# Layer-norm tail redivided between GpSimd and VectorE, with single-buffered split weights

A Trainium2 kernel in raw Bass, reviewed for correctness before it was run.

## The reference

~~~python
import numpy as np
import jax
import jax.numpy as jnp
def _softmax(x, axis=-1):
    return jax.nn.softmax(x, axis=axis)
def _gelu(x):
    return jax.nn.gelu(x, approximate=True)
def _silu(x):
    return jax.nn.silu(x)
def _sigmoid(x):
    return jax.nn.sigmoid(x)
def _layernorm(x, axis=-1, eps=1e-05):
    m = jnp.mean(x, axis=axis, keepdims=True)
    v = jnp.var(x, axis=axis, keepdims=True)
    return (x - m) / jnp.sqrt(v + eps)
def _scatter_add(tgt, idx, src, axis=0):
    return tgt.at[idx].add(src)
def _segment_sum(src, seg, n):
    return jax.ops.segment_sum(src, seg, n)
kernel_name = 'mk_adj_resnorm_d1_adj_r2_e16536'
def setup_inputs(seed: int=0):
    np.random.seed(seed)
    _w = jnp.asarray
    def _rec_inputs():
        import jax
        import jax.numpy as jnp
        _gk = jax.random.key(seed)
        x = -0.0002928 + 1 * jax.random.normal(jax.random.fold_in(_gk, 1), (2048, 256), jnp.float32)
        _a = jax.random.bernoulli(jax.random.fold_in(_gk, 2), 0.00390625, (2048, 2048))
        _a = jnp.logical_or(_a, jnp.swapaxes(_a, -1, -2))
        _a = jnp.logical_or(_a, jnp.eye(2048, dtype=bool))
        _af = _a.astype(jnp.float32)
        adj = _af
        return (x, adj)
    x, adj = _rec_inputs()
    def _L0_gnn_setup():
        import jax, jax.numpy as jnp
        import numpy as np
        N = 4096
        D = 256
        L = 2
        NEG_SLOPE = 0.01
        def _gat_layer(x, W, adj):
            proj = x @ W
            Wh, Ws = jnp.split(proj, 2, axis=-1)
            scores = Wh @ Ws.T
            a = jax.nn.softmax(scores, axis=-1) * adj
            out = a @ Wh
            out = out + x
            return jax.nn.leaky_relu(out, NEG_SLOPE)
        key = jax.random.key(seed)
        k1, k2, k3 = jax.random.split(key, 3)
        inputs = jax.random.normal(k1, (N, D), dtype=jnp.float32)
        adj = jax.random.randint(k2, (N, N), 0, 2).astype(jnp.float32)
        W_stack = jax.random.normal(k3, (L, D, 2 * D), dtype=jnp.float32) * (1.0 / np.sqrt(D))
        return {'inputs': inputs, 'adj': adj, 'W_stack': W_stack}
    _L0_gnn_all = _L0_gnn_setup()
    _L0_gnn_in = {k: v for k, v in _L0_gnn_all.items() if k in ('W_stack',)}
    del _L0_gnn_all
    return {'x': x, 'adj': adj, 'L0_gnn_W_stack': _L0_gnn_in['W_stack']}
def reference(x, adj, L0_gnn_W_stack):
    import jax
    import jax.numpy as jnp
    def _L0_gnn_ref(inputs, adj, W_stack):
        import jax, jax.numpy as jnp
        import numpy as np
        N = 4096
        D = 256
        L = 2
        NEG_SLOPE = 0.01
        def _gat_layer(x, W, adj):
            proj = x @ W
            Wh, Ws = jnp.split(proj, 2, axis=-1)
            scores = Wh @ Ws.T
            a = jax.nn.softmax(scores, axis=-1) * adj
            out = a @ Wh
            out = out + x
            return jax.nn.leaky_relu(out, NEG_SLOPE)
        x = inputs
        for l in range(W_stack.shape[0]):
            x = _gat_layer(x, W_stack[l], adj)
        return x
    x = _layernorm(x + _L0_gnn_ref(x, adj, L0_gnn_W_stack), axis=-1)
    return x
_drawn_inputs = setup_inputs
def setup_inputs(seed=0):
    import zlib
    import numpy as np
    out = dict(_drawn_inputs(seed))
    spreads = {}
    factors = {}
    for name, (base, spread) in spreads.items():
        noise = np.random.default_rng([zlib.crc32(name.encode()), seed]).standard_normal(out[name].shape)
        drawn = base * np.exp(spread * noise) if base else spread * noise
        out[name] = jnp.asarray(drawn.astype(out[name].dtype))
    for name, factor in factors.items():
        out[name] = (out[name] * factor).astype(out[name].dtype)
    return out
~~~

## The kernel before

This version passed the check below.

~~~python
from contextlib import ExitStack
import concourse.bass as bass
from concourse import mybir
F32 = mybir.dt.float32
F32R = mybir.dt.float32r
ALU = mybir.AluOpType
ACT = mybir.ActivationFunctionType
AX_X = mybir.AxisListType.X
P = 128
BANK = 512
NEG_SLOPE = 0.01
EPS = 1e-05
def gat_resnorm_kernel(nc: bass.Bass, x: bass.AP, adj: bass.AP, W: bass.AP, out: bass.AP):
    N, D = x.shape
    L = W.shape[0]
    T = N // P
    K = D // P
    C = N // BANK
    Q = C
    JB = BANK // P
    TP_BANKS = 3
    BANK_OF_GROUP = [q % TP_BANKS for q in range(Q)]
    assert K == 2 and C == 4 and T % 2 == 0 and T >= 8 and 2 * D == BANK
    x_dram = x.rearrange("(t p) d -> t p d", p=P)
    adj_dram = adj.rearrange("(t p) n -> t p n", p=P)
    out_dram = out.rearrange("(t p) d -> t p d", p=P)
    w_dram = W.rearrange("l (k p) c -> l p k c", p=P)
    with ExitStack() as ctx:
        def sb(name, shape, dt=F32):
            return ctx.enter_context(nc.sbuf_tensor(name, shape, dt))
        def sem(name):
            return ctx.enter_context(nc.semaphore(name))
        scores = ctx.enter_context(nc.psum_tensor("scores", [P, C, BANK], F32))
        tp = ctx.enter_context(nc.psum_tensor("tp", [P, TP_BANKS, BANK], F32))
        pv = ctx.enter_context(nc.psum_tensor("pv", [P, BANK], F32))
        ident = sb("ident", [P, P])
        w_raw = sb("w_raw", [P, K, 2 * D])
        w_hi = sb("w_hi", [P, L, K, 2 * D], F32R)
        w_lo = sb("w_lo", [P, L, K, 2 * D], F32R)
        x_all = sb("x_all", [P, L, T, D])
        x_stage = sb("x_stage", [P, 2, D])
        xT_hi = sb("xT_hi", [P, 2, K, P], F32R)
        xT_lo = sb("xT_lo", [P, 2, K, P], F32R)
        proj = sb("proj", [P, 2, 2 * D])
        wh = sb("wh", [P, T, 2 * D], F32R)
        whT = sb("whT", [P, T, K, P])
        whT_hi = sb("whT_hi", [P, 2, K, P], F32R)
        whT_lo = sb("whT_lo", [P, 2, K, P], F32R)
        wsT_hi = sb("wsT_hi", [P, K, N], F32R)
        wsT_lo = sb("wsT_lo", [P, K, N], F32R)
        adj_sb = sb("adj_sb", [P, 2, N])
        probs = sb("probs", [P, 2, N])
        probsT_hi = sb("probsT_hi", [P, Q, BANK], F32R)
        probsT_lo = sb("probsT_lo", [P, Q, BANK], F32R)
        bank_max = sb("bank_max", [P, 2, C])
        neg_max = sb("neg_max", [P, 2])
        row_sum = sb("row_sum", [P, 2])
        inv_sum = sb("inv_sum", [P, 2])
        pv_lo = sb("pv_lo", [P, 2, D])
        pv_res = sb("pv_res", [P, 2, D])
        pv_sum = sb("pv_sum", [P, 2, D])
        x_last = sb("x_last", [P, 2, D])
        resid = sb("resid", [P, 2, D])
        stats = sb("stats", [P, 2, nc.vector.BN_STATS_DIM])
        mean_var = sb("mean_var", [P, 2, 2])
        var_eps = sb("var_eps", [P, 2])
        inv_std = sb("inv_std", [P, 2])
        minus_half = sb("minus_half", [P, 1])
        normed = sb("normed", [P, 2, D])
        w_loaded = sem("w_loaded")
        x_loaded = [sem("x_loaded0"), sem("x_loaded1")]
        adj_loaded = [sem("adj_loaded0"), sem("adj_loaded1")]
        out_stored = [sem("out_stored0"), sem("out_stored1")]
        consts_ready = sem("consts_ready")
        w_hi_ready = sem("w_hi_ready")
        w_split = sem("w_split")
        x_staged = sem("x_staged")
        xT_ready = sem("xT_ready")
        xT_hi_ready = sem("xT_hi_ready")
        xT_split = sem("xT_split")
        proj_ready = sem("proj_ready")
        proj_copied = sem("proj_copied")
        wh_hi_ready = sem("wh_hi_ready")
        wh_split = sem("wh_split")
        wT_ready = sem("wT_ready")
        wsT_hi_ready = sem("wsT_hi_ready")
        wT_split = sem("wT_split")
        whT_hi_ready = sem("whT_hi_ready")
        whT_split = sem("whT_split")
        scores_ready = sem("scores_ready")
        bank_max_ready = sem("bank_max_ready")
        neg_max_ready = sem("neg_max_ready")
        probs_ready = sem("probs_ready")
        inv_sum_ready = sem("inv_sum_ready")
        masked = sem("masked")
        probsT_ready = sem("probsT_ready")
        probsT_hi_ready = sem("probsT_hi_ready")
        probsT_split = sem("probsT_split")
        pv_ready = sem("pv_ready")
        pv_lo_ready = sem("pv_lo_ready")
        pv_res_ready = sem("pv_res_ready")
        pv_sum_ready = sem("pv_sum_ready")
        x_next_ready = sem("x_next_ready")
        resid_ready = sem("resid_ready")
        stats_ready = sem("stats_ready")
        mean_var_ready = sem("mean_var_ready")
        var_eps_ready = sem("var_eps_ready")
        inv_std_ready = sem("inv_std_ready")
        normed_ready = sem("normed_ready")
        block = ctx.enter_context(nc.Block())
        @block.sync
        def _(sp):
            def load_x(t, b):
                sp.dma_start(x_all[:, 0, t, :], x_dram[t]).then_inc(x_loaded[b], 16)
            def load_adj(t, b):
                sp.dma_start(adj_sb[:, b, :], adj_dram[t]).then_inc(adj_loaded[b], 16)
            def store_out(t, b):
                sp.wait_ge(normed_ready, t + 1)
                sp.dma_start(out_dram[t], normed[:, b, :]).then_inc(out_stored[b], 16)
            load_x(0, 0)
            load_x(1, 1)
            with sp.Fori(1, T // 2) as u:
                for b in range(2):
                    sp.wait_ge(x_staged, 2 * u + b - 1)
                    load_x(2 * u + b, b)
            load_adj(0, 0)
            load_adj(1, 1)
            with sp.Fori(1, T // 2) as u:
                for b in range(2):
                    sp.wait_ge(masked, C * (2 * u + b - 1))
                    load_adj(2 * u + b, b)
            for b in range(2):
                sp.wait_ge(masked, C * (T + b - 1))
                load_adj(b, b)
            for b in range(2):
                sp.wait_ge(masked, C * (T + b + 1))
                load_adj(2 + b, b)
            with sp.Fori(2, T // 2) as u:
                for b in range(2):
                    sp.wait_ge(masked, C * (T + 2 * u + b - 1))
                    load_adj(2 * u + b, b)
                    store_out(2 * u + b - 4, b)
            for t in range(T - 4, T):
                store_out(t, t % 2)
            for b in range(2):
                sp.wait_ge(out_stored[b], 16 * (T // 2))
        @block.gpsimd
        def _(pool):
            nc.gpsimd.memset(ident[:], 0.0).then_inc(consts_ready, 1)
            pool.wait_ge(consts_ready, 1)
            nc.gpsimd.affine_select(out=ident[:], in_=ident[:], compare_op=ALU.not_equal, fill=1.0,
                                    base=0, pattern=[[-1, P]], channel_multiplier=1).then_inc(consts_ready, 1)
            nc.gpsimd.memset(minus_half[:], -0.5).then_inc(consts_ready, 1)
            def stage_x(l, t, b, reuse):
                g = l * T + t
                if l == 0:
                    pool.wait_ge(x_loaded[b], 16 * ((t - b) // 2 + 1) if isinstance(t, int) else 8 * (t - b) + 16)
                else:
                    pool.wait_ge(x_next_ready, t + 1)
                if reuse:
                    pool.wait_ge(xT_ready, g - 1)
                nc.gpsimd.tensor_copy(x_stage[:, b, :], x_all[:, l, t, :]).then_inc(x_staged, 1)
            def add_x(l, t, b):
                g = l * T + t
                pool.wait_ge(pv_lo_ready, g + 1)
                nc.gpsimd.tensor_tensor(pv_res[:, b, :], pv_lo[:, b, :], x_all[:, l, t, :],
                                        ALU.add).then_inc(pv_res_ready, 1)
            def add_resid(t, b, reuse):
                pool.wait_ge(x_next_ready, T * (L - 1) + t + 1)
                if reuse:
                    pool.wait_ge(normed_ready, t - 1)
                nc.gpsimd.tensor_tensor(resid[:, b, :], x_last[:, b, :], x_all[:, 0, t, :],
                                        ALU.add).then_inc(resid_ready, 1)
            def normalise(t, b, reuse):
                pool.wait_ge(mean_var_ready, t + 1)
                nc.gpsimd.tensor_scalar(var_eps[:, b:b + 1], mean_var[:, b, 1:2], EPS, None,
                                        ALU.add).then_inc(var_eps_ready, 1)
                pool.wait_ge(var_eps_ready, t + 1)
                nc.gpsimd.tensor_tensor(inv_std[:, b:b + 1], var_eps[:, b:b + 1], minus_half[:],
                                        ALU.pow).then_inc(inv_std_ready, 1)
                pool.wait_ge(inv_std_ready, t + 1)
                if reuse:
                    pool.wait_ge(out_stored[b], 8 * (t - b))
                nc.gpsimd.tensor_scalar(normed[:, b, :], resid[:, b, :], mean_var[:, b, 0:1],
                                        inv_std[:, b:b + 1], ALU.subtract, ALU.mult).then_inc(normed_ready, 1)
            for l in range(L):
                last = l == L - 1
                stage_x(l, 0, 0, l > 0)
                stage_x(l, 1, 1, l > 0)
                with pool.Fori(1, T // 2) as u:
                    for b in range(2):
                        stage_x(l, 2 * u + b, b, True)
                if not last:
                    with pool.Fori(0, T // 2) as u:
                        for b in range(2):
                            add_x(l, 2 * u + b, b)
                else:
                    add_x(l, 0, 0)
                    add_resid(0, 0, False)
                    add_x(l, 1, 1)
                    add_resid(1, 1, False)
                    normalise(0, 0, False)
                    add_x(l, 2, 0)
                    add_resid(2, 0, True)
                    normalise(1, 1, False)
                    add_x(l, 3, 1)
                    add_resid(3, 1, True)
                    normalise(2, 0, True)
                    with pool.Fori(2, T // 2) as u:
                        for b in range(2):
                            add_x(l, 2 * u + b, b)
                            add_resid(2 * u + b, b, True)
                            normalise(2 * u + b - 1, 1 - b, True)
                    normalise(T - 1, 1, True)
        @block.scalar
        def _(act):
            for l in range(L):
                if l > 0:
                    act.wait_ge(w_split, l)
                act.dma_start(w_raw[:], w_dram[l]).then_inc(w_loaded, 16)
                if l == 0:
                    continue
            def proj_evac(l, t, b, reuse, tail):
                g = l * T + t
                act.wait_ge(proj_ready, g + 1)
                if reuse:
                    act.wait_ge(wT_ready, g - 1)
                    act.wait_ge(wh_split, g - 1)
                nc.scalar.copy(proj[:, b, :], scores[:, b, :]).then_inc(proj_copied, 1)
            def xT_evac(l, t, b, reuse):
                g = l * T + t
                act.wait_ge(xT_ready, g + 1)
                if reuse:
                    act.wait_ge(proj_ready, g - 1)
                nc.scalar.copy(xT_hi[:, b, :, :], tp[:, b, 0:D].rearrange("p (k i) -> p k i", k=K)
                               ).then_inc(xT_hi_ready, 1)
            def wT_evac(l, t, b):
                g = l * T + t
                act.wait_ge(wT_ready, g + 1)
                nc.scalar.copy(wsT_hi[:, :, bass.ts(t, P)],
                               scores[:, 2 + b, D:2 * D].rearrange("p (k i) -> p k i", k=K)
                               ).then_inc(wsT_hi_ready, 1)
            def scale_pv_lo(l, t, b):
                g = l * T + t
                act.wait_ge(pv_ready, g + 1)
                act.wait_ge(inv_sum_ready, g + 1)
                nc.scalar.activation(pv_lo[:, b, :], pv[:, D:2 * D], ACT.Copy,
                                     scale=inv_sum[:, b:b + 1]).then_inc(pv_lo_ready, 1)
            def probsT_round(l, t, q):
                act.wait_ge(probsT_ready, Q * (l * T + t) + q + 1)
                nc.scalar.copy(probsT_hi[:, q, :], tp[:, BANK_OF_GROUP[q], :]).then_inc(probsT_hi_ready, 1)
            def exponentials(l, t, b):
                g = l * T + t
                act.wait_ge(neg_max_ready, g + 1)
                nc.scalar.activation(probs[:, b, :], scores[:, :, :].rearrange("p c n -> p (c n)"), ACT.Exp,
                                     bias=neg_max[:, b:b + 1], accum_out=row_sum[:, b:b + 1]
                                     ).then_inc(probs_ready, 1)
            for l in range(L):
                again = l > 0
                xT_evac(l, 0, 0, again)
                xT_evac(l, 1, 1, again)
                proj_evac(l, 0, 0, again, False)
                xT_evac(l, 2, 0, True)
                proj_evac(l, 1, 1, again, False)
                wT_evac(l, 0, 0)
                with act.Fori(1, T // 2 - 1) as u:
                    for b in range(2):
                        xT_evac(l, 2 * u + b + 1, 1 - b, True)
                        proj_evac(l, 2 * u + b, b, True, False)
                        wT_evac(l, 2 * u + b - 1, 1 - b)
                xT_evac(l, T - 1, 1, True)
                proj_evac(l, T - 2, 0, True, False)
                wT_evac(l, T - 3, 1)
                proj_evac(l, T - 1, 1, True, False)
                wT_evac(l, T - 2, 0)
                wT_evac(l, T - 1, 1)
                exponentials(l, 0, 0)
                for q in range(Q):
                    probsT_round(l, 0, q)
                exponentials(l, 1, 1)
                with act.Fori(1, T // 2) as u:
                    for b in range(2):
                        s = 2 * u + b
                        scale_pv_lo(l, s - 2, b)
                        for q in range(Q):
                            probsT_round(l, s - 1, q)
                        exponentials(l, s, b)
                scale_pv_lo(l, T - 2, 0)
                for q in range(Q):
                    probsT_round(l, T - 1, q)
                scale_pv_lo(l, T - 1, 1)
        @block.vector
        def _(dve):
            def split_w(l):
                dve.wait_ge(w_loaded, 16 * (l + 1))
                nc.vector.tensor_copy(w_hi[:, l, :, :], w_raw[:]).then_inc(w_hi_ready, 1)
                dve.wait_ge(w_hi_ready, l + 1)
                nc.vector.tensor_tensor(w_lo[:, l, :, :], w_raw[:], w_hi[:, l, :, :].bitcast(F32),
                                        ALU.subtract).then_inc(w_split, 1)
            def xT_rest(l, t, b):
                g = l * T + t
                dve.wait_ge(xT_hi_ready, g + 1)
                nc.vector.tensor_tensor(xT_lo[:, b, :, :], tp[:, b, 0:D].rearrange("p (k i) -> p k i", k=K),
                                        xT_hi[:, b, :, :].bitcast(F32), ALU.subtract).then_inc(xT_split, 1)
            def split_wh(l, t, b):
                g = l * T + t
                dve.wait_ge(proj_copied, g + 1)
                nc.vector.tensor_copy(wh[:, t, 0:D], proj[:, b, 0:D]).then_inc(wh_hi_ready, 1)
                dve.wait_ge(wh_hi_ready, g + 1)
                nc.vector.tensor_tensor(wh[:, t, D:2 * D], proj[:, b, 0:D], wh[:, t, 0:D].bitcast(F32),
                                        ALU.subtract).then_inc(wh_split, 1)
            def wT_rest(l, t, b):
                g = l * T + t
                dve.wait_ge(wsT_hi_ready, g + 1)
                halves = scores[:, 2 + b, :].rearrange("p (h k i) -> p h k i", h=2, k=K)
                nc.vector.tensor_copy(whT[:, t, :, :], halves[:, 0])
                nc.vector.tensor_tensor(wsT_lo[:, :, bass.ts(t, P)], halves[:, 1],
                                        wsT_hi[:, :, bass.ts(t, P)].bitcast(F32),
                                        ALU.subtract).then_inc(wT_split, 1)
            def split_whT(l, t, b, reuse):
                g = l * T + t
                if reuse:
                    dve.wait_ge(scores_ready, C * (g - 1))
                nc.vector.tensor_copy(whT_hi[:, b, :, :], whT[:, t, :, :]).then_inc(whT_hi_ready, 1)
                dve.wait_ge(whT_hi_ready, g + 1)
                nc.vector.tensor_tensor(whT_lo[:, b, :, :], whT[:, t, :, :], whT_hi[:, b, :, :].bitcast(F32),
                                        ALU.subtract).then_inc(whT_split, 1)
            def maximum(l, t, b, c):
                dve.wait_ge(scores_ready, C * (l * T + t) + c + 1)
                nc.vector.tensor_reduce(bank_max[:, b, c:c + 1], scores[:, c, :], AX_X,
                                        ALU.max).then_inc(bank_max_ready, 1)
            def negate_max(l, t, b):
                dve.wait_ge(bank_max_ready, C * (l * T + t + 1))
                nc.vector.tensor_reduce(neg_max[:, b:b + 1], bank_max[:, b, :], AX_X, ALU.max,
                                        negate=True).then_inc(neg_max_ready, 1)
            def mask(l, t, b):
                g = l * T + t
                dve.wait_ge(probs_ready, g + 1)
                dve.wait_ge(adj_loaded[b], 8 * (g - b) + 16)
                for c in range(C):
                    cols = slice(c * BANK, (c + 1) * BANK)
                    nc.vector.tensor_tensor(probs[:, b, cols], probs[:, b, cols], adj_sb[:, b, cols],
                                            ALU.mult).then_inc(masked, 1)
                nc.vector.reciprocal(inv_sum[:, b:b + 1], row_sum[:, b:b + 1]).then_inc(inv_sum_ready, 1)
            def probsT_rest(l, t, q):
                dve.wait_ge(probsT_hi_ready, Q * (l * T + t) + q + 1)
                nc.vector.tensor_tensor(probsT_lo[:, q, :], tp[:, BANK_OF_GROUP[q], :],
                                        probsT_hi[:, q, :].bitcast(F32), ALU.subtract
                                        ).then_inc(probsT_split, 1)
            def epilogue(l, t, b, reuse):
                g = l * T + t
                dve.wait_ge(pv_res_ready, g + 1)
                nc.vector.scalar_tensor_tensor(out=pv_sum[:, b, :], in0=pv[:, 0:D], scalar=inv_sum[:, b:b + 1],
                                               in1=pv_res[:, b, :], op0=ALU.mult, op1=ALU.add
                                               ).then_inc(pv_sum_ready, 1)
                dve.wait_ge(pv_sum_ready, g + 1)
                if l < L - 1:
                    dst = x_all[:, l + 1, t, :]
                else:
                    dst = x_last[:, b, :]
                    if reuse:
                        dve.wait_ge(resid_ready, t - 1)
                nc.vector.scalar_tensor_tensor(out=dst, in0=pv_sum[:, b, :], scalar=NEG_SLOPE,
                                               in1=pv_sum[:, b, :], op0=ALU.mult, op1=ALU.max
                                               ).then_inc(x_next_ready, 1)
            def statistics(t, b):
                dve.wait_ge(resid_ready, t + 1)
                nc.vector.bn_stats(stats[:, b, :], resid[:, b, :]).then_inc(stats_ready, 1)
                dve.wait_ge(stats_ready, t + 1)
                nc.vector.bn_aggr(mean_var[:, b, :], stats[:, b, :]).then_inc(mean_var_ready, 1)
            def step(l, s, b, scoring=True, finish=True, norm=True, split=True, reuse=True):
                mask(l, s - 1, 1 - b)
                if finish:
                    epilogue(l, s - 2, b, reuse)
                if split:
                    split_whT(l, s + 1, 1 - b, True)
                if scoring:
                    for c in range(C - 1):
                        maximum(l, s, b, c)
                probsT_rest(l, s - 1, 0)
                probsT_rest(l, s - 1, 1)
                if scoring:
                    maximum(l, s, b, C - 1)
                    negate_max(l, s, b)
                if norm and l == L - 1:
                    statistics(s - 2, b)
                for q in range(2, Q):
                    probsT_rest(l, s - 1, q)
            split_w(0)
            for l in range(L):
                xT_rest(l, 0, 0)
                if l == 0:
                    for later in range(1, L):
                        split_w(later)
                xT_rest(l, 1, 1)
                split_wh(l, 0, 0)
                xT_rest(l, 2, 0)
                split_wh(l, 1, 1)
                wT_rest(l, 0, 0)
                with dve.Fori(1, T // 2 - 1) as u:
                    for b in range(2):
                        xT_rest(l, 2 * u + b + 1, 1 - b)
                        split_wh(l, 2 * u + b, b)
                        wT_rest(l, 2 * u + b - 1, 1 - b)
                xT_rest(l, T - 1, 1)
                split_wh(l, T - 2, 0)
                wT_rest(l, T - 3, 1)
                split_whT(l, 0, 0, l > 0)
                split_whT(l, 1, 1, l > 0)
                split_wh(l, T - 1, 1)
                wT_rest(l, T - 2, 0)
                wT_rest(l, T - 1, 1)
                for c in range(C):
                    maximum(l, 0, 0, c)
                negate_max(l, 0, 0)
                step(l, 1, 1, finish=False, norm=False)
                step(l, 2, 0, reuse=False)
                step(l, 3, 1, reuse=False)
                with dve.Fori(2, T // 2 - 1) as u:
                    for b in range(2):
                        step(l, 2 * u + b, b)
                step(l, T - 2, 0)
                step(l, T - 1, 1, split=False)
                step(l, T, 0, scoring=False, split=False)
                epilogue(l, T - 1, 1, True)
                if l == L - 1:
                    statistics(T - 1, 1)
        @block.tensor
        def _(pe):
            def transpose_x(l, t, b, reuse):
                g = l * T + t
                pe.wait_ge(x_staged, g + 1)
                if reuse:
                    pe.wait_ge(xT_split, g - 1)
                for k in range(K):
                    mm = nc.tensor.transpose(tp[:, b, k * P:(k + 1) * P], x_stage[:, b, k * P:(k + 1) * P],
                                             ident[:])
                mm.then_inc(xT_ready, 1)
            def project(l, t, b, reuse):
                g = l * T + t
                pe.wait_ge(xT_split, g + 1)
                if reuse:
                    pe.wait_ge(proj_copied, g - 1)
                for k in range(K):
                    nc.tensor.matmul(scores[:, b, :], xT_hi[:, b, k, :], w_hi[:, l, k, :],
                                     start=(k == 0), stop=False)
                    nc.tensor.matmul(scores[:, b, :], xT_hi[:, b, k, :], w_lo[:, l, k, :],
                                     start=False, stop=False)
                    mm = nc.tensor.matmul(scores[:, b, :], xT_lo[:, b, k, :], w_hi[:, l, k, :],
                                          start=False, stop=(k == K - 1))
                mm.then_inc(proj_ready, 1)
            def transpose_w(l, t, b, reuse):
                g = l * T + t
                pe.wait_ge(proj_copied, g + 1)
                if reuse:
                    pe.wait_ge(wT_split, g - 1)
                for h in range(2 * K):
                    mm = nc.tensor.transpose(scores[:, 2 + b, h * P:(h + 1) * P],
                                             proj[:, b, h * P:(h + 1) * P], ident[:])
                mm.then_inc(wT_ready, 1)
            def score(l, t, b, c):
                for k in range(K):
                    cols = slice(c * BANK, (c + 1) * BANK)
                    nc.tensor.matmul(scores[:, c, :], whT_hi[:, b, k, :], wsT_hi[:, k, cols],
                                     start=(k == 0), stop=False)
                    nc.tensor.matmul(scores[:, c, :], whT_hi[:, b, k, :], wsT_lo[:, k, cols],
                                     start=False, stop=False)
                    mm = nc.tensor.matmul(scores[:, c, :], whT_lo[:, b, k, :], wsT_hi[:, k, cols],
                                          start=False, stop=(k == K - 1))
                mm.then_inc(scores_ready, 1)
            def transpose_probs(l, t, b, q):
                g = l * T + t
                pe.wait_ge(masked, C * g + q + 1)
                bank = BANK_OF_GROUP[q]
                if q >= TP_BANKS:
                    pe.wait_ge(probsT_split, Q * g + q - TP_BANKS + 1)
                elif not (isinstance(t, int) and g == 0):
                    held = max(r for r in range(Q) if BANK_OF_GROUP[r] == bank)
                    pe.wait_ge(probsT_split, Q * (g - 1) + held + 1)
                for j in range(JB):
                    lhs = probs[:, b, (q * JB + j) * P:(q * JB + j + 1) * P]
                    mm = nc.tensor.transpose(tp[:, bank, j * P:(j + 1) * P], lhs, ident[:])
                mm.then_inc(probsT_ready, 1)
            def weigh(l, t, q):
                g = l * T + t
                pe.wait_ge(probsT_split, Q * g + q + 1)
                if q == 0 and not (isinstance(t, int) and g == 0):
                    pe.wait_ge(pv_sum_ready, g)
                for j in range(JB):
                    first, final = q == 0 and j == 0, q == Q - 1 and j == JB - 1
                    rows = q * JB + j
                    hi, lo = (a[:, q, j * P:(j + 1) * P] for a in (probsT_hi, probsT_lo))
                    def with_lo():
                        nc.tensor.matmul(pv[:, 0:D], lo, wh[:, rows, 0:D], start=False, stop=False)
                    if final:
                        with_lo()
                    mm = nc.tensor.matmul(pv[:, :], hi, wh[:, rows, :], start=first, stop=final)
                    if not final:
                        with_lo()
                if q == Q - 1:
                    mm.then_inc(pv_ready, 1)
            def step(l, s, b):
                g = l * T + s
                pe.wait_ge(whT_split, g + 1)
                pe.wait_ge(probs_ready, g)
                for c in range(C - 1):
                    score(l, s, b, c)
                transpose_probs(l, s - 1, 1 - b, 0)
                transpose_probs(l, s - 1, 1 - b, 1)
                score(l, s, b, C - 1)
                value_rest(l, s - 1, 1 - b)
            def value_rest(l, t, b):
                transpose_probs(l, t, b, 2)
                weigh(l, t, 0)
                transpose_probs(l, t, b, 3)
                for q in range(1, Q):
                    weigh(l, t, q)
            pe.wait_ge(consts_ready, 2)
            for l in range(L):
                again = l > 0
                transpose_x(l, 0, 0, again)
                transpose_x(l, 1, 1, again)
                pe.wait_ge(w_split, l + 1)
                project(l, 0, 0, again)
                transpose_x(l, 2, 0, True)
                project(l, 1, 1, again)
                transpose_w(l, 0, 0, again)
                with pe.Fori(1, T // 2 - 1) as u:
                    for b in range(2):
                        transpose_x(l, 2 * u + b + 1, 1 - b, True)
                        project(l, 2 * u + b, b, True)
                        transpose_w(l, 2 * u + b - 1, 1 - b, True)
                transpose_x(l, T - 1, 1, True)
                project(l, T - 2, 0, True)
                transpose_w(l, T - 3, 1, True)
                project(l, T - 1, 1, True)
                transpose_w(l, T - 2, 0, True)
                transpose_w(l, T - 1, 1, True)
                pe.wait_ge(whT_split, l * T + 1)
                pe.wait_ge(wh_split, (l + 1) * T)
                pe.wait_ge(wT_split, (l + 1) * T)
                for c in range(C):
                    score(l, 0, 0, c)
                step(l, 1, 1)
                with pe.Fori(1, T // 2) as u:
                    for b in range(2):
                        step(l, 2 * u + b, b)
                transpose_probs(l, T - 1, 1, 0)
                transpose_probs(l, T - 1, 1, 1)
                value_rest(l, T - 1, 1)
_INS = ['x', 'adj', 'L0_gnn_W_stack']
_OUTS = [((2048, 256), 'float32')]
def kernel(**inputs):
    import numpy as _np
    import concourse.bacc as _bacc
    from concourse import mybir as _mybir
    from concourse.bass_utils import run_bass_kernel_spmd as _run
    nc = _bacc.Bacc("TRN2", target_bir_lowering=False, num_devices=1)
    arrays, args = {}, []
    for name in _INS:
        a = _np.ascontiguousarray(inputs[name])
        arrays[f"in_{name}_dram"] = a
        args.append(nc.dram_tensor(f"in_{name}_dram", a.shape, _mybir.dt.from_np(a.dtype), kind="ExternalInput").ap())
    for i, (shape, dtype) in enumerate(_OUTS):
        dt = _mybir.dt.from_np(_np.dtype(dtype))
        args.append(nc.dram_tensor(f"out_{i}_dram", shape, dt, kind="ExternalOutput").ap())
    gat_resnorm_kernel(nc, *args)
    r = _run(nc, [arrays], core_ids=[0])
    got = tuple(r.results[0][f"out_{i}_dram"] for i in range(len(_OUTS)))
    return got[0]
~~~

## The change

The change moves the wide [128, 256] normalise operation from GpSimd to VectorE, leaving GpSimd only the [128, 1] work of adding epsilon and raising to the power of minus one half. VectorE runs each normalise but the last tile's one step after the statistics of its tile, and in `step` another instruction is placed between `bn_stats` and `bn_aggr`. Both layers' raw weights are loaded up front on separate semaphores. The hi/lo split weights then need only one buffer, rewritten for layer 1 once layer 0's projections are done.

~~~diff
--- before.py
+++ after.py
@@ -33,11 +33,11 @@
         scores = ctx.enter_context(nc.psum_tensor("scores", [P, C, BANK], F32))
         tp = ctx.enter_context(nc.psum_tensor("tp", [P, TP_BANKS, BANK], F32))
         pv = ctx.enter_context(nc.psum_tensor("pv", [P, BANK], F32))
         ident = sb("ident", [P, P])
-        w_raw = sb("w_raw", [P, K, 2 * D])
-        w_hi = sb("w_hi", [P, L, K, 2 * D], F32R)
-        w_lo = sb("w_lo", [P, L, K, 2 * D], F32R)
+        w_raw = sb("w_raw", [P, L, K, 2 * D])
+        w_hi = sb("w_hi", [P, K, 2 * D], F32R)
+        w_lo = sb("w_lo", [P, K, 2 * D], F32R)
         x_all = sb("x_all", [P, L, T, D])
         x_stage = sb("x_stage", [P, 2, D])
         xT_hi = sb("xT_hi", [P, 2, K, P], F32R)
         xT_lo = sb("xT_lo", [P, 2, K, P], F32R)
@@ -65,10 +65,11 @@
         mean_var = sb("mean_var", [P, 2, 2])
         var_eps = sb("var_eps", [P, 2])
         inv_std = sb("inv_std", [P, 2])
         minus_half = sb("minus_half", [P, 1])
+        eps = sb("eps", [P, 1])
         normed = sb("normed", [P, 2, D])
-        w_loaded = sem("w_loaded")
+        w_loaded = [sem(f"w_loaded{l}") for l in range(L)]
         x_loaded = [sem("x_loaded0"), sem("x_loaded1")]
         adj_loaded = [sem("adj_loaded0"), sem("adj_loaded1")]
         out_stored = [sem("out_stored0"), sem("out_stored1")]
         consts_ready = sem("consts_ready")
@@ -150,8 +151,10 @@
             pool.wait_ge(consts_ready, 1)
             nc.gpsimd.affine_select(out=ident[:], in_=ident[:], compare_op=ALU.not_equal, fill=1.0,
                                     base=0, pattern=[[-1, P]], channel_multiplier=1).then_inc(consts_ready, 1)
             nc.gpsimd.memset(minus_half[:], -0.5).then_inc(consts_ready, 1)
+            nc.gpsimd.memset(eps[:], EPS).then_inc(consts_ready, 1)
+            pool.wait_ge(consts_ready, 4)
             def stage_x(l, t, b, reuse):
                 g = l * T + t
                 if l == 0:
                     pool.wait_ge(x_loaded[b], 16 * ((t - b) // 2 + 1) if isinstance(t, int) else 8 * (t - b) + 16)
@@ -170,20 +173,15 @@
                 if reuse:
                     pool.wait_ge(normed_ready, t - 1)
                 nc.gpsimd.tensor_tensor(resid[:, b, :], x_last[:, b, :], x_all[:, 0, t, :],
                                         ALU.add).then_inc(resid_ready, 1)
-            def normalise(t, b, reuse):
+            def inverse_std(t, b):
                 pool.wait_ge(mean_var_ready, t + 1)
-                nc.gpsimd.tensor_scalar(var_eps[:, b:b + 1], mean_var[:, b, 1:2], EPS, None,
+                nc.gpsimd.tensor_tensor(var_eps[:, b:b + 1], mean_var[:, b, 1:2], eps[:],
                                         ALU.add).then_inc(var_eps_ready, 1)
                 pool.wait_ge(var_eps_ready, t + 1)
                 nc.gpsimd.tensor_tensor(inv_std[:, b:b + 1], var_eps[:, b:b + 1], minus_half[:],
                                         ALU.pow).then_inc(inv_std_ready, 1)
-                pool.wait_ge(inv_std_ready, t + 1)
-                if reuse:
-                    pool.wait_ge(out_stored[b], 8 * (t - b))
-                nc.gpsimd.tensor_scalar(normed[:, b, :], resid[:, b, :], mean_var[:, b, 0:1],
-                                        inv_std[:, b:b + 1], ALU.subtract, ALU.mult).then_inc(normed_ready, 1)
             for l in range(L):
                 last = l == L - 1
                 stage_x(l, 0, 0, l > 0)
                 stage_x(l, 1, 1, l > 0)
@@ -194,34 +192,24 @@
                     with pool.Fori(0, T // 2) as u:
                         for b in range(2):
                             add_x(l, 2 * u + b, b)
                 else:
-                    add_x(l, 0, 0)
-                    add_resid(0, 0, False)
-                    add_x(l, 1, 1)
-                    add_resid(1, 1, False)
-                    normalise(0, 0, False)
-                    add_x(l, 2, 0)
-                    add_resid(2, 0, True)
-                    normalise(1, 1, False)
-                    add_x(l, 3, 1)
-                    add_resid(3, 1, True)
-                    normalise(2, 0, True)
+                    for t in range(4):
+                        add_x(l, t, t % 2)
+                        add_resid(t, t % 2, t >= 2)
+                        if t:
+                            inverse_std(t - 1, 1 - t % 2)
                     with pool.Fori(2, T // 2) as u:
                         for b in range(2):
                             add_x(l, 2 * u + b, b)
                             add_resid(2 * u + b, b, True)
-                            normalise(2 * u + b - 1, 1 - b, True)
-                    normalise(T - 1, 1, True)
+                            inverse_std(2 * u + b - 1, 1 - b)
+                    inverse_std(T - 1, 1)
         @block.scalar
         def _(act):
             for l in range(L):
-                if l > 0:
-                    act.wait_ge(w_split, l)
-                act.dma_start(w_raw[:], w_dram[l]).then_inc(w_loaded, 16)
-                if l == 0:
-                    continue
-            def proj_evac(l, t, b, reuse, tail):
+                act.dma_start(w_raw[:, l, :, :], w_dram[l]).then_inc(w_loaded[l], 16)
+            def proj_evac(l, t, b, reuse):
                 g = l * T + t
                 act.wait_ge(proj_ready, g + 1)
                 if reuse:
                     act.wait_ge(wT_ready, g - 1)
@@ -258,21 +246,21 @@
             for l in range(L):
                 again = l > 0
                 xT_evac(l, 0, 0, again)
                 xT_evac(l, 1, 1, again)
-                proj_evac(l, 0, 0, again, False)
+                proj_evac(l, 0, 0, again)
                 xT_evac(l, 2, 0, True)
-                proj_evac(l, 1, 1, again, False)
+                proj_evac(l, 1, 1, again)
                 wT_evac(l, 0, 0)
                 with act.Fori(1, T // 2 - 1) as u:
                     for b in range(2):
                         xT_evac(l, 2 * u + b + 1, 1 - b, True)
-                        proj_evac(l, 2 * u + b, b, True, False)
+                        proj_evac(l, 2 * u + b, b, True)
                         wT_evac(l, 2 * u + b - 1, 1 - b)
                 xT_evac(l, T - 1, 1, True)
-                proj_evac(l, T - 2, 0, True, False)
+                proj_evac(l, T - 2, 0, True)
                 wT_evac(l, T - 3, 1)
-                proj_evac(l, T - 1, 1, True, False)
+                proj_evac(l, T - 1, 1, True)
                 wT_evac(l, T - 2, 0)
                 wT_evac(l, T - 1, 1)
                 exponentials(l, 0, 0)
                 for q in range(Q):
@@ -291,12 +279,14 @@
                 scale_pv_lo(l, T - 1, 1)
         @block.vector
         def _(dve):
             def split_w(l):
-                dve.wait_ge(w_loaded, 16 * (l + 1))
-                nc.vector.tensor_copy(w_hi[:, l, :, :], w_raw[:]).then_inc(w_hi_ready, 1)
+                dve.wait_ge(w_loaded[l], 16)
+                if l > 0:
+                    dve.wait_ge(proj_ready, l * T)
+                nc.vector.tensor_copy(w_hi[:], w_raw[:, l, :, :]).then_inc(w_hi_ready, 1)
                 dve.wait_ge(w_hi_ready, l + 1)
-                nc.vector.tensor_tensor(w_lo[:, l, :, :], w_raw[:], w_hi[:, l, :, :].bitcast(F32),
+                nc.vector.tensor_tensor(w_lo[:], w_raw[:, l, :, :], w_hi[:].bitcast(F32),
                                         ALU.subtract).then_inc(w_split, 1)
             def xT_rest(l, t, b):
                 g = l * T + t
                 dve.wait_ge(xT_hi_ready, g + 1)
@@ -365,14 +355,23 @@
                                                ).then_inc(x_next_ready, 1)
             def statistics(t, b):
                 dve.wait_ge(resid_ready, t + 1)
                 nc.vector.bn_stats(stats[:, b, :], resid[:, b, :]).then_inc(stats_ready, 1)
-                dve.wait_ge(stats_ready, t + 1)
+            def aggregate(b):
                 nc.vector.bn_aggr(mean_var[:, b, :], stats[:, b, :]).then_inc(mean_var_ready, 1)
-            def step(l, s, b, scoring=True, finish=True, norm=True, split=True, reuse=True):
+            def normalise(t, b, reuse):
+                if reuse:
+                    dve.wait_ge(out_stored[b], 8 * (t - b))
+                dve.wait_ge(inv_std_ready, t + 1)
+                nc.vector.tensor_scalar(normed[:, b, :], resid[:, b, :], mean_var[:, b, 0:1],
+                                        inv_std[:, b:b + 1], ALU.subtract, ALU.mult).then_inc(normed_ready, 1)
+            def step(l, s, b, scoring=True, finish=True, split=True):
+                first = isinstance(s, int)
                 mask(l, s - 1, 1 - b)
+                if l == L - 1 and not (first and s < 3):
+                    normalise(s - 3, 1 - b, not (first and s < 5))
                 if finish:
-                    epilogue(l, s - 2, b, reuse)
+                    epilogue(l, s - 2, b, not (first and s < 4))
                 if split:
                     split_whT(l, s + 1, 1 - b, True)
                 if scoring:
                     for c in range(C - 1):
@@ -381,18 +380,19 @@
                 probsT_rest(l, s - 1, 1)
                 if scoring:
                     maximum(l, s, b, C - 1)
                     negate_max(l, s, b)
-                if norm and l == L - 1:
+                if l == L - 1 and finish:
                     statistics(s - 2, b)
-                for q in range(2, Q):
-                    probsT_rest(l, s - 1, q)
+                    dve.wait_ge(stats_ready, s - 1)
+                    probsT_rest(l, s - 1, 2)
+                    aggregate(b)
+                else:
+                    probsT_rest(l, s - 1, 2)
+                probsT_rest(l, s - 1, 3)
             split_w(0)
             for l in range(L):
                 xT_rest(l, 0, 0)
-                if l == 0:
-                    for later in range(1, L):
-                        split_w(later)
                 xT_rest(l, 1, 1)
                 split_wh(l, 0, 0)
                 xT_rest(l, 2, 0)
                 split_wh(l, 1, 1)
@@ -409,23 +409,30 @@
                 split_whT(l, 1, 1, l > 0)
                 split_wh(l, T - 1, 1)
                 wT_rest(l, T - 2, 0)
                 wT_rest(l, T - 1, 1)
+                if l < L - 1:
+                    split_w(l + 1)
                 for c in range(C):
                     maximum(l, 0, 0, c)
                 negate_max(l, 0, 0)
-                step(l, 1, 1, finish=False, norm=False)
-                step(l, 2, 0, reuse=False)
-                step(l, 3, 1, reuse=False)
-                with dve.Fori(2, T // 2 - 1) as u:
+                step(l, 1, 1, finish=False)
+                for t in range(2, 6):
+                    step(l, t, t % 2)
+                with dve.Fori(3, T // 2 - 1) as u:
                     for b in range(2):
                         step(l, 2 * u + b, b)
                 step(l, T - 2, 0)
                 step(l, T - 1, 1, split=False)
                 step(l, T, 0, scoring=False, split=False)
+                if l == L - 1:
+                    normalise(T - 2, 0, True)
                 epilogue(l, T - 1, 1, True)
                 if l == L - 1:
                     statistics(T - 1, 1)
+                    dve.wait_ge(stats_ready, T)
+                    aggregate(1)
+                    normalise(T - 1, 1, True)
         @block.tensor
         def _(pe):
             def transpose_x(l, t, b, reuse):
                 g = l * T + t
@@ -441,13 +448,13 @@
                 pe.wait_ge(xT_split, g + 1)
                 if reuse:
                     pe.wait_ge(proj_copied, g - 1)
                 for k in range(K):
-                    nc.tensor.matmul(scores[:, b, :], xT_hi[:, b, k, :], w_hi[:, l, k, :],
+                    nc.tensor.matmul(scores[:, b, :], xT_hi[:, b, k, :], w_hi[:, k, :],
                                      start=(k == 0), stop=False)
-                    nc.tensor.matmul(scores[:, b, :], xT_hi[:, b, k, :], w_lo[:, l, k, :],
+                    nc.tensor.matmul(scores[:, b, :], xT_hi[:, b, k, :], w_lo[:, k, :],
                                      start=False, stop=False)
-                    mm = nc.tensor.matmul(scores[:, b, :], xT_lo[:, b, k, :], w_hi[:, l, k, :],
+                    mm = nc.tensor.matmul(scores[:, b, :], xT_lo[:, b, k, :], w_hi[:, k, :],
                                           start=False, stop=(k == K - 1))
                 mm.then_inc(proj_ready, 1)
             def transpose_w(l, t, b, reuse):
                 g = l * T + t
~~~

## The check

The check is the build for the chip, then a run in the instruction-level simulator with its race detector on. The run must end, and the outputs must be finite and agree with the reference within bounds. The ways it can end:

A. it passes
B. a data race: two accesses to the same memory (SBUF, PSUM or DRAM) that nothing orders, a PSUM bank conflict among them
C. a semaphore race: a wait that different increments can meet, or an increment or clear that is not ordered with a wait and can change what the wait sees
D. deadlock or hang: instructions wait on each other for ever, whether the build finds the cycle, the simulator stops, or the run times out
E. NaN or inf turns up in an output or on the way
F. wrong values: finite, but they differ from the reference by more than the check allows
G. a read of memory that was never written or still holds another tile's data, or an access out of bounds
H. the build refuses the kernel: no space, an operand or instruction that the hardware rules do not allow, or a check of the builder such as low-precision accumulation
I. the chip stops the program with an error

## The review, before the run

**Least trusted: the cycle between VectorE and GpSimd in layer 1.** Each engine runs its own stream in order, so the position of every wait matters.

The VectorE `step(l, s, b)` runs `mask(l, s - 1, ...)`, then `normalise(s - 3, ...)`, then `epilogue(l, s - 2, ...)`. `normalise(t)` blocks on `dve.wait_ge(inv_std_ready, t + 1)`.

GpSimd runs `add_x(t)`, `add_resid(t)`, then `inverse_std(t - 1)`. `add_resid(t)` blocks on `pool.wait_ge(x_next_ready, T * (L - 1) + t + 1)`, which `epilogue(t)` meets.

With numbers, T = 16 and l = 1:
- Layer 0 leaves `x_next_ready` at 16. Step 2 runs `epilogue(0)`, making it 17, then `statistics(0)` and `aggregate(0)`, so `mean_var_ready` is 1.
- Step 3 calls `normalise(0, 0, False)`, because `not (first and s < 3)` is true. It waits for `inv_std_ready >= 1`.
- GpSimd has finished `add_x(0)` and `add_resid(0)`. No inverse follows at t = 0, because of `if t:`. At t = 1 it can pass `add_x(1)`, which needs only `scale_pv_lo` from ScalarE. It then reaches `add_resid(1)` and waits for `x_next_ready >= 18`.
- The 18th increment is `epilogue(1)`, which stands in step 3 after `normalise(0)`.
- `inverse_std(0)`, the only producer of `inv_std_ready` = 1, stands after `add_resid(1)`.

VectorE therefore waits for GpSimd and GpSimd for VectorE, and no other engine increments either semaphore. The old code avoided this because its normalise ran on GpSimd, so VectorE never waited for it before `epilogue`. Running `epilogue(s - 2)` before `normalise(s - 3)`, or `inverse_std(t - 1)` before `add_resid(t)`, would open the cycle. The cycle does not depend on timing or data.

**Could something fail earlier?**
- Weights: each DMA has its own slot and semaphore (`w_raw[:, l, :, :]`, `w_loaded[l]`). Safe.
- `w_hi`/`w_lo` reuse: `dve.wait_ge(proj_ready, l * T)` is 16, after every layer-0 projection has read them. PE waits for `w_split` at 2 before layer 1's first projection. Safe, and no cycle, since `wT_rest(T - 1)` already follows those projections.
- Constants: `consts_ready` has four ordered GpSimd increments. PE waits for 2 (`ident` complete), and GpSimd waits for 4 before using `eps` and `minus_half`. Safe.
- `stats` to `bn_aggr`: `dve.wait_ge(stats_ready, s - 1)` equals t + 1 for t = s - 2. Safe.
- `mean_var` read by `normalise`: the producing `bn_aggr` is ordered through `mean_var_ready`, `var_eps_ready` and `inv_std_ready`. Safe.
- `var_eps` and `inv_std` slot reuse: `aggregate(t + 2)` follows `normalise(t)` on VectorE, and GpSimd waits for that aggregate. Safe.
- `resid` reuse: `add_resid(t)` waits for `normed_ready >= t - 1`, so `normalise(t - 2)` has read the slot. Safe.
- `normed` reuse: `out_stored[b]` is compared with `8 * (t - b)`, a multiple of 16. Only one store per slot is in flight. Safe.
- Trips: steps 2 to 5 are peeled, `Fori(3, 7)` covers 6 to 13, and 14, 15 and 16 follow. The tail adds `normalise(14)` and `normalise(15)`, which makes 16 in all.
- SBUF: `w_raw` grows by 4 KiB per partition and `w_hi`/`w_lo` shrink by 4 KiB each, so there is space.
- PSUM banks and start flags are unchanged. `tensor_scalar` with two fp32 [P, 1] pointers on VectorE is legal.
- Numerics: `(var + eps) ** -0.5`, subtract and multiply are unchanged.

All of layer 0 and layer 1's first two steps can run. The program then stops in step 3 of layer 1, before any output tile is stored.

Chances: A 2%, B 1%, C 1%, D 94%, E 0%, F 1%, G 0%, H 1%, I 0%.

Forecast: D.

## The result

The version deadlocked.

~~~text
DeadlockException: Deadlock detected!
simulate(): machine quiescent with 22 timeline(s) still parked — deadlock:
  core 0 I-1517: parked on SemWait { wait: SyncWait { sync_type: semaphore, id: 142, ant_name: Some("inv_std_ready"), wait_mode: sem_ge_imm, wait_value: Some(1), wait_reg: None }, receive_overhead_ns: 7 }
  core 0 I-1519: parked on DeviceAcquire { device: Engine { engine: DVE, component: WAIT_STAGE }, role: OTHER, parts: DeviceParts { mask: 65535, mode: 0 } }
  core 0 I-1521: parked on DeviceAcquire { device: Engine { engine: DVE, component: WAIT_STAGE }, role: OTHER, parts: DeviceParts { mask: 65535, mode: 0 } }
  core 0 I-1523: parked on DeviceAcquire { device: Engine { engine: DVE, component: WAIT_STAGE }, role: OTHER, parts: DeviceParts { mask: 65535, mode: 0 } }
  core 0 I-1525: parked on DeviceAcquire { device: Engine { engine: DVE, component: WAIT_STAGE }, role: OTHER, parts: DeviceParts { mask: 65535, mode: 0 } }
  core 0 I-1527: parked on DeviceAcquire { device: Engine { engine: DVE, component: WAIT_STAGE }, role: OTHER, parts: DeviceParts { mask: 65535, mode: 0 } }
  core 0 I-1529: parked on DeviceAcquire { device: Engine { engine: DVE, component: WAIT_STAGE }, role: OTHER, parts: DeviceParts { mask: 65535, mode: 0 } }
  core 0 I-1531: parked on DeviceAcquire { device: Engine { engine: DVE, component: WAIT_STAGE }, role: OTHER, parts: DeviceParts { mask: 65535, mode: 0 } }
  core 0 I-1533: parked on DeviceAcquire { device: Engine { engine: DVE, component: WAIT_STAGE }, role: OTHER, parts: DeviceParts { mask: 65535, mode: 0 } }
  core 0 I-1541: parked on DeviceAcquire { device: Engine { engine: DVE, component: ISSUE_QUEUE }, role: OTHER, parts: DeviceParts { mask: 65535, mode: 0 } }
  core 0 I-2855: parked on SemWait { wait: SyncWait { sync_type: semaphore, id: 132, ant_name: Some("probsT_split"), wait_mode: sem_ge_reg, wait_value: None, wait_reg: Some("PE_tmp_2824") }, receive_overhead_ns: 12 }
  core 0 I-2986: parked on SemWait { wait: SyncWait { sync_type: semaphore, id: 143, ant_name: Some("normed_ready"), wait_mode: sem_ge_reg, wait_value: None, wait_reg: Some("SP_tmp_147") }, receive_overhead_ns: 0 }
  core 0 I-319: parked on SemWait { wait: SyncWait { sync_type: semaphore, id: 137, ant_name: Some("x_next_ready"), wait_mode: sem_ge_imm, wait_value: Some(18), wait_reg: None }, receive_overhead_ns: 35 }
  core 0 I-321: parked on DeviceAcquire { device: Engine { engine: Pool, component: WAIT_STAGE }, role: OTHER, parts: DeviceParts { mask: 65535, mode: 0 } }
  c
~~~

## The repair

A later version passed the same check. Against the failing version:

~~~diff
--- before.py
+++ after.py
@@ -195,14 +195,14 @@
                 else:
                     for t in range(4):
                         add_x(l, t, t % 2)
-                        add_resid(t, t % 2, t >= 2)
                         if t:
                             inverse_std(t - 1, 1 - t % 2)
+                        add_resid(t, t % 2, t >= 2)
                     with pool.Fori(2, T // 2) as u:
                         for b in range(2):
                             add_x(l, 2 * u + b, b)
+                            inverse_std(2 * u + b - 1, 1 - b)
                             add_resid(2 * u + b, b, True)
-                            inverse_std(2 * u + b - 1, 1 - b)
                     inverse_std(T - 1, 1)
         @block.scalar
         def _(act):
~~~

## Which parts matter

Each of these was run through the same check:

- only the part of the repair at lines 198 to 201 (from `add_resid(t, t % 2, t >= 2)`) of the failing version: deadlocked, as before
- only the part of the repair at lines 204 to 205 (from `add_resid(2 * u + b, b, True)`) of the failing version: deadlocked, as before

## Why

The fault is a cycle between two in-order streams in layer 1, made by the order of lines on VectorE and on GpSimd.

On VectorE, `step` runs `mask(l, s - 1, 1 - b)`, then `normalise(s - 3, ...)`, then `epilogue(l, s - 2, ...)`. `normalise(t)` waits at `dve.wait_ge(inv_std_ready, t + 1)`. Only `inverse_std` on GpSimd increments that semaphore.

On GpSimd, the failing version runs for each tile `add_x`, then `add_resid(t, t % 2, t >= 2)`, then, from tile 1 on, `inverse_std(t - 1, 1 - t % 2)`. `add_resid(t)` waits at `pool.wait_ge(x_next_ready, T * (L - 1) + t + 1)`. Only `epilogue` on VectorE increments that semaphore.

With T = 16, layer 0 leaves `x_next_ready` at 16, and step 2 of layer 1 runs `epilogue` for tile 0, making it 17. Step 3 first reaches `normalise(0)`, which needs `inv_std_ready` at 1. Its producer, `inverse_std(0)`, stands behind `add_resid(1)`. That call needs `x_next_ready` at 18, which comes from `epilogue` of tile 1, and this stands behind `normalise(0)` in step 3.

The message shows both ends. I-1517 is parked on `inv_std_ready` with `wait_value: Some(1)`, and I-319 on `x_next_ready` with `wait_value: Some(18)`. Other VectorE and Pool entries are queued behind them.

The other two printed semaphore waits follow from this; their values are in registers, so the numbers here are counted from the code.
- SP passes its `masked` wait of 76, which step 3's `mask` meets. It then waits in `store_out(0)` for `normed_ready`.
- PE reaches `weigh` for tile 2, q = 0, which needs `probsT_split` at 73. VectorE has made only 72, because step 3's `probsT_rest` comes after `normalise`.

The repair puts `inverse_std(t - 1)` before `add_resid(t)`. `inverse_std(t - 1)` needs only `aggregate` of tile t - 1, done in VectorE step t + 1. `add_x(t)`, still in front of it, needs only work from that step or earlier. So `inv_std_ready` can reach t before VectorE meets `normalise(t - 1)` in step t + 2. VectorE then runs `epilogue(t)`, and `add_resid(t)` is freed. This removes the cycle itself; no wait is dropped or loosened.

Both parts of this repair are needed, since the same order stood in the peeled part and in the `Fori`. The part runs decide this.
- With only the loop part, tiles 0 to 3 keep the bad order and the cycle above remains.
- With only the peeled part, the first cycle goes, and the count puts the next one at tile 4. On trip u = 2, b = 0, GpSimd waits in `add_resid(4)` for `x_next_ready` at 21, with `inverse_std(3)` behind it. VectorE step 6 waits in `normalise(3)` for `inv_std_ready` at 4, ahead of `epilogue` of tile 4.

The repair does not touch the weight buffers, the per-layer `w_loaded` semaphores, `eps`, or the instruction placed between `bn_stats` and `bn_aggr`. With them unchanged, the later version passed the check.

The messages of the two part runs are not shown, so where each stopped rests on the count. Placing VectorE's `epilogue` before `normalise`, in `step` and also in the tail after `step(l, T, 0, ...)`, would be another way to open the cycle; not run.

## On a chip

It would hang a chip as well: two in-order engine streams each wait for an increment that stands behind the other's wait, whatever the timing. This rests on the code and on the Trainium skill's page "Debugging Trainium Hangs", which lists an unsatisfiable set of semaphore waits as a usual cause of a kernel-level hang; no chip run is shown.

## The review in hindsight

The review was right on the letter, the place and the values. The deciding step was to write each engine's stream in order and put numbers on the two waits: "It then reaches `add_resid(1)` and waits for `x_next_ready >= 18`", set against `normalise(0)` waiting for `inv_std_ready >= 1`. Both appear in the tool's message. One of the two remedies it named, moving `inverse_std(t - 1)` before `add_resid(t)`, is the repair that passed.

Its other remedy is incomplete as worded. "Running `epilogue(s - 2)` before `normalise(s - 3)`" covers only `step`. The tail has `normalise(T - 2, 0, True)` before `epilogue(l, T - 1, 1, True)`, and with GpSimd's order unchanged that pair forms the same cycle for tiles 14 and 15 (not run).

## What to carry to other kernels

When a piece of work moves from one engine to another, its wait moves into a different in-order stream. List each stream in code order, and for every new wait check that the producer does not stand behind a wait that this stream satisfies only later. Software-pipelined code can repeat such an order in the peeled part, the loop and the tail. Here the repair on GpSimd had to reorder both the peeled part and the loop, and correcting either alone still deadlocked.
